# A change to a kernel

A Trainium2 kernel in raw Bass. Each change is traced through the code before it is run; then its result is given, and at the end why.

## The inputs

From the reference program:

~~~python
kernel_name = 'mk_adj_ffn_d2_adj_r2_b71f40'
~~~

The reference program's inputs, by name, type and shape:

~~~text
x: float32 [32, 256, 128]
adj: float32 [32, 256, 256]
L0_gnn_w_se: float32 [3, 128]
L0_gnn_b_se: float32 [3]
L0_gnn_conv1_w: float32 [128, 128, 1]
L0_gnn_bn1_g: float32 [128]
L0_gnn_bn1_b: float32 [128]
L0_gnn_bn1_m: float32 [128]
L0_gnn_bn1_v: float32 [128]
L0_gnn_conv2_w: float32 [128, 128, 17]
L0_gnn_bn2_g: float32 [128]
L0_gnn_bn2_b: float32 [128]
L0_gnn_bn2_m: float32 [128]
L0_gnn_bn2_v: float32 [128]
L0_gnn_w_msg: float32 [128, 128]
L0_gnn_b_msg: float32 [128]
L0_gnn_w_ih: float32 [384, 256]
L0_gnn_b_ih: float32 [384]
L0_gnn_w_hh: float32 [384, 128]
L0_gnn_b_hh: float32 [384]
L0_ffn_W_in: float32 [128, 644]
L0_ffn_conv_w: float32 [384, 4]
L0_ffn_conv_b: float32 [384]
L0_ffn_dt_bias: float32 [4]
L0_ffn_A_log: float32 [4]
L0_ffn_D: float32 [4]
L0_ffn_norm_w: float32 [256]
L0_ffn_W_out: float32 [256, 128]
L0_ffn_W_lin: float32 [128, 128]
L0_ffn_b_lin: float32 [128]
L1_gnn_weight: float32 [128, 128]
L1_gnn_bias: float32 [128]
L1_ffn_router_w: float32 [8, 128]
L1_ffn_w1: float32 [8, 341, 128]
L1_ffn_w2: float32 [8, 128, 341]
L1_ffn_w3: float32 [8, 341, 128]
~~~

## The kernel

This version passes the check below. Parts that the changes do not touch are left out, as marked.

~~~python
from contextlib import ExitStack
import concourse.bass as bass
from concourse import mybir
F32 = mybir.dt.float32
F32R = mybir.dt.float32r
ACT = mybir.ActivationFunctionType
ALU = mybir.AluOpType
AX = mybir.AxisListType
P = 128
BS = 32
N = 256
T = 4
G = 2
S = T * P
STEPS = BS * N // S
NT = STEPS * T
# ... lines 17 to 23 left out
    def live(self):
        return not isinstance(self.t, int) or 0 <= self.t < self.steps
# ... lines 26 to 34 left out
def need(eng, sem, count):
    if isinstance(count, int) and count <= 0:
        return
    eng.wait_ge(sem, count)
# ... lines 39 to 51 left out
class Phase:
# ... lines 53 to 58 left out
    def sb(self, name, shape, dt=F32):
        return self.ctx.enter_context(self.nc.sbuf_tensor(self.name + name, shape, dt))
    def pair(self, name, shape):
        return Pair(self.sb(name + "_hi", shape, F32R), self.sb(name + "_lo", shape, F32R))
    def psum(self, name, shape):
        return self.ctx.enter_context(self.nc.psum_tensor(self.name + name, shape, F32))
# ... lines 65 to 87 left out
def gnn_phase(nc, x_dram, adjT_dram, adj_dram, w, X, norm, eye):
    TAPS = 17
# ... lines 90 to 92 left out
    MS = M + EVEN - 1
# ... lines 94 to 97 left out
    with ExitStack() as ctx:
# ... lines 99 to 115 left out
        minus_half = sb("minus_half", [P, 4])
# ... lines 117 to 119 left out
        stats = sb("stats", [P, 2, T, 6])
# ... lines 121 to 126 left out
        xs = pair("xs", [P, 2, S])
# ... lines 128 to 130 left out
        hs = pair("hs", [P, G, MS])
# ... lines 132 to 178 left out
        stats_done, mv_done, veps_done, rstd_done = sem("stats_done"), sem("mv_done"), sem("veps_done"), sem("rstd_done")
# ... lines 180 to 187 left out
        dist_done, exp_done, masked, A_split = (sem(s) for s in ("dist_done", "exp_done", "masked", "A_split"))
        conv2_done, v_ready, xc_hi_f, xc_split = (sem(s) for s in ("conv2_done", "v_ready", "xc_hi_f", "xc_split"))
        nmp_done, nmp_hi, nmp_split = sem("nmp_done"), sem("nmp_hi"), sem("nmp_split")
        ghn_done, gh_ready, r_done, z_done, n_done = (sem(s) for s in ("ghn_done", "gh_ready", "r_done", "z_done", "n_done"))
        tr_ready, tz_ready, rg_ready, u_ready, tn_ready, d_ready, g_ready, hT_ready = (
            sem(s) for s in ("tr_ready", "tz_ready", "rg_ready", "u_ready", "tn_ready", "d_ready", "g_ready", "hT_ready"))
        back_done, x_updated = sem("back_done"), sem("x_updated")
# ... lines 195 to 218 left out
        def _(pool):
# ... lines 220 to 242 left out
            def body(s):
# ... lines 244 to 247 left out
                if isinstance(s.t, int) and s.t == 0:
                    pool.wait_ge(w_in[CONV2], 16)
                    taps = stages[CONV2][:].rearrange("p (k d) -> p k d", k=TAPS)
# ... lines 251 to 272 left out
        def _(act):
# ... lines 274 to 282 left out
            def body(s):
# ... lines 284 to 343 left out
                if b.live():
                    act.wait_ge(r_done, b.t + 1)
                    need(act, rg_ready, b.t)
                    act.activation(tr[:], p_r[:], ACT.Tanh, bias=scales[:, 4:5], scale=0.5).then_inc(tr_ready, 1)
                    act.wait_ge(z_done, b.t + 1)
                    need(act, g_ready, b.t)
                    act.activation(tz[:], p_z[:], ACT.Tanh, bias=scales[:, 5:6], scale=0.5).then_inc(tz_ready, 1)
                    act.wait_ge(u_ready, b.t + 1)
                    need(act, hT_ready, b.t)
                    act.activation(tn[:], n_arg[:], ACT.Tanh, bias=vecs[:, B_IH + 2:B_IH + 3]).then_inc(tn_ready, 1)
                if s.live():
                    act.wait_ge(dist_done, s.t + 1)
                    need(act, masked, s.t)
                    act.activation(E[:], p_dist[:], ACT.Exp).then_inc(exp_done, 1)
                    act.wait_ge(rows_in[s.p], 16 * (s.u + 1))
                    for j in range(T):
                        need(act, deg_done, T * s.t + j - 1)
                        act.activation(summed[:, j % 2], adj[:, s.p, j], ACT.Copy, accum_out=norm[:, 0, bass.ds(s.t * T + j, 1)]).then_inc(deg_done, 1)
            run_steps(act, body, 1)
        @block.vector
        def _(dve):
            def body(s):
# ... lines 366 to 379 left out
                if b.live():
                    dve.wait_ge(exp_done, b.t + 1)
                    dve.wait_ge(adj_in[b.p], 16 * (b.u + 1))
                    dve.tensor_tensor(Am[:], E[:], adjT[:, b.p], ALU.mult).then_inc(masked, 1)
                    dve.wait_ge(masked, b.t + 1)
# ... lines 385 to 409 left out
                if a.live():
                    dve.wait_ge(x_hi_f, 2 * (a.t + 1))
                    need(dve, n_done, a.t - 1)
                    dve.tensor_tensor(xs.lo[:, a.p], p_xT[:], xs.hi[:, a.p].bitcast(F32), ALU.subtract).then_inc(x_split, 1)
# ... lines 414 to 421 left out
                if c.live():
                    dve.wait_ge(back_done, c.t + 1)
                    xt = X[:, bass.ts(c.t, T), :].rearrange("p t d -> p (t d)")
                    dve.tensor_tensor(xt, xt, p_back, ALU.add).then_inc(x_updated, 1)
# ... lines 426 to 455 left out
                if b.live():
# ... lines 457 to 459 left out
                    if c.live():
                        dve.wait_ge(x_updated, c.t + 1)
                        need(dve, next_norm, c.t)
                    dve.scalar_tensor_tensor(out=v[:], in0=tr[:], scalar=1.0, in1=gh[:], op0=ALU.add, op1=ALU.mult).then_inc(rg_ready, 1)
                if c.live():
                    if not b.live():
                        dve.wait_ge(x_updated, c.t + 1)
                        need(dve, next_norm, c.t)
                    for j in range(T):
                        dve.bn_stats(next_stats[:, j, :], X[:, c.t * T + j, :]).then_inc(next_stats_done, 1)
# ... lines 470 to 476 left out
                if c.live():
                    if not b.live():
                        dve.wait_ge(next_stats_done, T * (c.t + 1))
                    for j in range(T):
                        dve.bn_aggr(next_mv[:, j, :], next_stats[:, j, :]).then_inc(next_mv_done, 1)
                    dve.wait_ge(next_mv_done, T * (c.t + 1))
                    dve.tensor_copy(norm[:, 1:3, bass.ds(c.t * T, T)], next_mv[:].rearrange("p t k -> p k t")).then_inc(next_norm, 1)
            run_steps(dve, body, 3)
        @block.tensor
        def _(pe):
            pe.wait_ge(eye_in, 16)
            def body(s):
# ... lines 489 to 560 left out
                if b.live():
                    pe.wait_ge(xc_split, b.t + 1)
                    pe.wait_ge(nmp_split, b.t + 1)
                    for k, (bank, done) in enumerate(((p_r, r_done), (p_z, z_done), (p_n, n_done))):
# ... lines 565 to 571 left out
HEADS = 4
HD = 64
DI = HEADS * HD
DS = 64
XBC = DI + 2 * DS
TAPS = 4
DT, NEG_CUM = 0, 1
def mamba_weights(nc, ctx, w):
    shapes = {
        "w_in": ([P, DI + XBC], w["W_in_zx"]),
        "w_outT": ([P, DI], w["W_outT"]),
# ... lines 583 to 585 left out
        "never": ([P, P], w["never"]),
        "b_lin": ([P, P], spread(w["b_lin"])),
    }
    return {name: (ctx.enter_context(nc.sbuf_tensor("m_" + name, shape, F32)), src) for name, (shape, src) in shapes.items()}
def mamba_phase(nc, w, next_weights, X, XT, table, norm, inv, cum_dram, eye):
# ... lines 591 to 597 stand in the diff
        w_in, w_outT, w_lin, vecs, D, never, b_lin = (next_weights[name][0] for name in ("w_in", "w_outT", "w_lin", "vecs", "D", "never", "b_lin"))
        w_dt = sb("w_dt", [P, SEQ_ROWS + P])
        per_row = sb("per_row", [P, 2])
        A_pos = sb("A_pos", [P, 1])
        ones_row = sb("ones_row", [P, N])
        dt_, dA, cum_ = (sb(s, [P, N]) for s in ("dt", "dA", "cum_rows"))
        w_out = sb("w_out", [P, 2, P])
        minus_half, ones, eps = sb("minus_half", [P, T]), sb("ones", [P, 1]), sb("eps", [P, 1])
        cum = sb("cum", [P, 2, HEADS, S])
        late = sb("late", [P, 2, HEADS, G, P])
        c_ = sb("c", [P, 2, 3, G, N])
        xs = sb("xs", [P, 3, 2, S])
        zs = sb("zs", [P, 3, 2, S])
        Bt, Ct = sb("Bt", [DS, 2, S]), sb("Ct", [DS, 2, S])
        xdt = sb("xdt", [P, 2, T, DI])
        dec = sb("dec", [P, G, HEADS, NB])
        W = sb("W", [P, 2, G, HEADS, NB])
        skip = sb("skip", [P, 2, P])
        y2 = sb("y2", [P, 2, 2, S])
        sq = sb("sq", [P, 2, S])
        sqs = sb("sqs", [P, S])
        ms, rs = sb("ms", [P, 2, T]), sb("rs", [P, 2, T])
        stats = sb("stats", [P, T, 6])
        xn = y2[:].rearrange("p a k s -> p (a k s)")[:, 0:3 * S].rearrange("p (b t d) -> p b t d", b=3, t=T)
        logs, rough, vr, vrr = (sqs[:, k * P:(k + 1) * P].rearrange("p (k t) -> p k t", k=2) for k in range(4))
        absu, e_, l_, u_ = (sq[:, k // 2, k % 2 * N:(k % 2 + 1) * N] for k in range(4))
        p_x = ph.psum("p_x", [P, 3, S])
        p_zY = ph.psum("p_zY", [P, 2, S])
        p_hG = ph.psum("p_hG", [P, 2, S])
# ... lines 627 to 632 stand in the diff
        p_turned = [bank.rearrange("p (c d) -> p c d", c=2) for bank in (p_hG[:, 0, 0:N], p_o[:, N:2 * N])]
        names = ("cleared rows_in next_loaded eps_ready ones_ready logs_done rough_done chain inv_ready xn_ready xT_done XT_ready dt_done A_ready "
                 "abs_ready e_ready l_ready u_ready dt_ready dA_ready cum_ready turned_done table_ready written "
                 "consts w2_done w2_ready x_done first_tap taps z_done zs_ready xs_ready B_ready C_ready xh_done xdt_ready G_done "
                 "masked first_late late_biased late_ready dec_ready W_ready Y_done y2_ready sq_ready sqs_ready ss_done ms_ready rs_ready out_done biased x_updated skip_ready stats_done mv_done")
# ... lines 638 to 647 stand in the diff
        def _(sp):
            sp.dma_start(per_row[:], w["dt_rows"]).then_inc(q["rows_in"], 16)
            sp.wait_ge(q["cleared"], 1)
            sp.dma_start(w_dt[:, SEQ_ROWS:P], w["W_dt"]).then_inc(q["rows_in"], 16)
            for dst, src in next_weights.values():
                sp.dma_start(dst[:], src).then_inc(q["next_loaded"], 16)
            sp.wait_ge(q["cum_ready"], 1)
            sp.dma_start(cum_dram.rearrange("h (j l) -> j h l", l=N), cum_[:]).then_inc(q["written"], 16)
# ... lines 656 to 662 stand in the diff
            pool.memset(eps[:], EPS).then_inc(q["eps_ready"], 1)
            pool.memset(w_dt[:], 0.0).then_inc(q["cleared"], 1)
            pool.memset(ones_row[:], 1.0).then_inc(q["ones_ready"], 1)
            pool.memset(minus_half[:], -0.5).then_inc(q["consts"], 1)
            pool.memset(ones[:], 1.0).then_inc(q["consts"], 1)
            pool.wait_ge(q["consts"], 2)
# ... lines 669 to 680 stand in the diff
                    pool.tensor_tensor(rows[:, :, :, 0], rows[:, :, :, 0], triangle, ALU.add).then_inc(q["masked"], 1)
                    if s:
                        pool.wait_ge(q["table_ready"], 4)
                        pool.tensor_tensor(late[:, s % 2], rows[:, :, :, 1], late_bias(s), ALU.add).then_inc(q["late_biased"], 1)
                        pool.wait_ge(q["late_biased"], s)
                        pool.tensor_tensor(late[:, s % 2], late[:, s % 2], triangle, ALU.add).then_inc(q["late_ready"], 1)
                    for half in range(2):
# ... lines 688 to 696 stand in the diff
            act.wait_ge(q["eps_ready"], 1)
            act.activation(logs[:], norm[:, 0:3:2], ACT.Ln, bias=eps[:, 0:1]).then_inc(q["logs_done"], 1)
            act.wait_ge(q["logs_done"], 1)
            act.activation(rough[:], logs[:], ACT.Exp, scale=-0.5).then_inc(q["rough_done"], 1)
            act.wait_ge(q["rows_in"], 16 * 2)
            act.activation(A_pos[:], per_row[:, 1:2], ACT.Exp).then_inc(q["A_ready"], 1)
            def first_taps(s):
                for k in range(3):
                    act.wait_ge(q["x_done"], 3 * s + k + 1)
                    last_tap = k * TAPS + TAPS - 1
                    act.activation(c_[:, s % 2, k], p_x[:, k].rearrange("p (g n) -> p g n", g=G), ACT.Identity, scale=vecs[:, last_tap:last_tap + 1],
                                   bias=vecs[:, 3 * TAPS + k:3 * TAPS + k + 1]).then_inc(q["first_tap"], 1)
            for s in range(STEPS):
# ... lines 710 to 712 left out
            act.activation(absu[:], p_dt, ACT.Abs, bias=per_row[:, 0:1]).then_inc(q["abs_ready"], 1)
            act.wait_ge(q["abs_ready"], 1)
            act.activation(e_[:], absu[:], ACT.Exp, scale=-1.0).then_inc(q["e_ready"], 1)
            act.wait_ge(q["e_ready"], 1)
            act.activation(l_[:], e_[:], ACT.Ln, bias=1.0).then_inc(q["l_ready"], 1)
            act.wait_ge(q["next_loaded"], 16 * len(next_weights))
            first_taps(0)
            act.wait_ge(q["w2_done"], 1)
            for k in range(2):
                act.activation(w_out[:, k, :], p_w2[:, k], ACT.Copy, scale=vecs[:, 15 + k:16 + k]).then_inc(q["w2_ready"], 1)
            pieces = table[:].rearrange("p (j c) k h -> p k c j h", c=2)
            act.wait_ge(q["turned_done"], 1)
# ... lines 725 to 771 stand in the diff
            dve.wait_ge(q["rough_done"], 1)
            dve.scalar_tensor_tensor(out=vr[:], in0=norm[:, 0:3:2], scalar=EPS, in1=rough[:], op0=ALU.add, op1=ALU.mult).then_inc(q["chain"], 1)
            dve.wait_ge(q["chain"], 1)
            dve.scalar_tensor_tensor(out=vrr[:], in0=vr[:], scalar=-0.5, in1=rough[:], op0=ALU.mult, op1=ALU.mult).then_inc(q["chain"], 1)
# ... lines 776 to 778 left out
            for s in range(STEPS):
                need(dve, q["xT_done"], s - 2)
                for j in range(T):
                    t = s * T + j
                    dve.tensor_scalar(xn[:, s % 3, j, :], X[:, t, :], norm[:, 1, t:t + 1], inv[:, 1, t:t + 1], ALU.subtract, ALU.mult).then_inc(q["xn_ready"], 1)
            def later_taps(s):
                for tap in range(TAPS - 1):
                    shift = TAPS - 1 - tap
                    for k in range(3):
                        if tap == 0:
                            dve.wait_ge(q["first_tap"], 3 * s + k + 1)
                        else:
                            dve.wait_ge(q["taps"], 9 * s + 3 * (tap - 1) + k + 1)
                        out = c_[:, s % 2, k, :, shift:]
                        x = p_x[:, k].rearrange("p (g n) -> p g n", g=G)[:, :, 0:N - shift]
                        dve.scalar_tensor_tensor(out=out, in0=x, scalar=vecs[:, k * TAPS + tap:k * TAPS + tap + 1], in1=out, op0=ALU.mult, op1=ALU.add).then_inc(q["taps"], 1)
            dve.wait_ge(q["next_loaded"], 16 * len(next_weights))
            for k in range(2):
                dve.tensor_scalar(skip[:, k], eye[:], D[:, k:k + 1], None, ALU.mult).then_inc(q["skip_ready"], 1)
# ... lines 798 to 802 left out
            dve.wait_ge(q["dt_ready"], 1)
            dve.wait_ge(q["A_ready"], 1)
            dve.tensor_scalar(dA[:], dt_[:], A_pos[:, 0:1], -1.0, ALU.mult, ALU.mult).then_inc(q["dA_ready"], 1)
            dve.wait_ge(q["dA_ready"], 1)
# ... lines 807 to 856 stand in the diff
                xT = XT[:, s * S:(s + 1) * S]
                for k in range(3):
                    pe.matmul(p_x[:, k], w_in[:, DI + k * P:DI + (k + 1) * P], xT, start=True, stop=True).then_inc(q["x_done"], 1)
            for i in range(STEPS + 1):
                s, b = i, i - 1
                if live(s):
                    pe.wait_ge(q["xn_ready"], T * (s + 1))
                    need(pe, q["XT_ready"], s - 2)
                    for j in range(T):
                        last = pe.transpose(p_xT[s % 3][:, j * P:(j + 1) * P], xn[:, s % 3, j, :], eye[:])
                    last.then_inc(q["xT_done"], 1)
                if live(b):
# ... lines 869 to 871 left out
                    for g in range(G):
                        j = b * G + g
                        last = pe.matmul(p_dt, w_dt[:, SEQ_ROWS - HEADS * j:SEQ_ROWS - HEADS * j + P], XT[:, j * N:(j + 1) * N], start=j == 0, stop=j == BS - 1)
# ... lines 875 to 881 left out
            pe.wait_ge(q["XT_ready"], STEPS)
            for k in range(2):
                last = pe.matmul(p_zY[:, k], w_in[:, k * P:(k + 1) * P], XT[:, 0:S], start=True, stop=True)
            last.then_inc(q["z_done"], 1)
            def turn(src, k):
                for c in range(2):
                    last = pe.transpose(p_turned[k][:, c], src[:, c * P:(c + 1) * P], eye[:])
                last.then_inc(q["turned_done"], 1)
# ... lines 890 to 898 stand in the diff
                    x_product(s)
                    if s == 1:
                        pe.wait_ge(q["cum_ready"], 1)
                        turn(cum_, NEG_CUM)
                    need(pe, q["zs_ready"], s)
                    need(pe, q["y2_ready"], s - 2)
                    for k in range(2):
                        last = pe.matmul(p_zY[:, k], w_in[:, k * P:(k + 1) * P], xT, start=True, stop=True)
# ... lines 907 to 959 stand in the diff
TOPK = 2
H = 341
HP = H + 1
CH = [(0, P), (P, P), (2 * P, H - 2 * P)]
PASS = NT + EX
RUN = PASS - 1
# ... lines 966 to 978 left out
def dispatch_phase(nc, w, X, norm, dinv, rows, source, words, filled, pad_at, nothing, experts, adjT_dram, sorted_dram, eye):
# ... lines 980 to 984 left out
    TG = GROUP * T
    PICK, DEST = TAKE, TAKE + 1
    KE = TOPK * EX
    END = STEPS + DEST + 1
    w1, w3, w2 = experts
    with ExitStack() as ctx:
        ph = Phase(nc, ctx, "c_")
        sb, sem = ph.sb, ph.sem
        weight, bias = sb("weight", [P, P]), sb("bias", [P, P])
        router, rev = sb("router", [P, EX]), sb("rev", [P, EX])
        before, ones = sb("before", [P, P]), sb("ones", [P, P])
# ... lines 996 to 1006 left out
        scale, shift = sb("scale", [P, 2, T]), sb("shift", [P, 2, T])
        eps = sb("eps", [P, 1])
        xs = sb("xs", [P, 2, T, P])
# ... lines 1010 to 1014 left out
        m1, m2, f1, f2, z, den, gate, e2 = (sb(s, [P, TG]) for s in ("m1", "m2", "f1", "f2", "z", "den", "gate", "e2"))
# ... lines 1016 to 1039 left out
        def live(s):
            return 0 <= s < STEPS
# ... lines 1042 to 1049 left out
        def _(sp):
            def load(i):
                sp.dma_start(adjT[:, i % ADJ], adjT_dram[i * G:(i + 1) * G].rearrange("g (a m) n -> m g a n", m=P)).then_inc(adjT_in[i % ADJ], 16)
            load(0)
            sp.dma_start(bias[:], spread(w["gcn_b"])).then_inc(q["bias_in"], 16)
# ... lines 1055 to 1078 left out
        def _(pool):
            pool.memset(ones[:], 1.0).then_inc(q["early"], 1)
            pool.memset(eps[:], EPS).then_inc(q["early"], 1)
# ... lines 1082 to 1090 left out
            for i in range(END + 1):
                for s in range(2 * i, min(2 * i + 2, STEPS)):
                    pool.wait_ge(q["xs_ready"], T * (i + 1))
                    tt = slice(s * T, (s + 1) * T)
                    pool.tensor_tensor(rows[:, tt, RES:RES + P], X[:, tt, :], bb, ALU.add).then_inc(q["biased"], 1)
# ... lines 1096 to 1112 left out
        def _(act):
            act.preload_act_table_set("natural_log_exp_and_others")
            act.wait_ge(q["early"], 2)
            act.activation(logs1[:], norm[:, 2], ACT.Ln, bias=eps[:, 0:1]).then_inc(q["logs1_done"], 1)
            act.wait_ge(q["logs1_done"], 1)
            act.activation(rough1[:], logs1[:], ACT.Exp, scale=-0.5).then_inc(q["rough1_done"], 1)
            for i in range(END):
                s, a, c, e, f = i - XS, i - AGG, i - NORM2, i - COPY2, i - TAKE
                if live(c):
                    act.wait_ge(q["mv2_done"], T * (c + 1))
                    need(act, q["rough_done"], c)
                    act.activation(logs[:], mv[:, c % 2, :, 1], ACT.Ln, bias=eps[:, 0:1]).then_inc(q["logs_done"], 1)
                    act.wait_ge(q["logs_done"], c + 1)
                    need(act, q["scale_ready"], c)
                    act.activation(rough[:], logs[:], ACT.Exp, scale=-0.5).then_inc(q["rough_done"], 1)
# ... lines 1128 to 1136 left out
                if live(s):
                    need(act, q["agg_done"], s - 1)
                    act.wait_ge(q["norm1_ready"], 2)
                    for j in range(T):
                        t = s * T + j
                        act.activation(xs[:, s % 2, j], X[:, t], ACT.Identity, bias=shift1[:, t:t + 1], scale=scale1[:, t:t + 1]).then_inc(q["xs_ready"], 1)
# ... lines 1143 to 1151 left out
                if live(c):
                    act.wait_ge(q["shift_ready"], c + 1)
                    for j in range(T):
                        t = c * T + j
                        act.activation(rows[:, t, XN:XN + P], rows[:, t, RES:RES + P], ACT.Identity, bias=shift[:, c % 2, j:j + 1], scale=scale[:, c % 2, j:j + 1]).then_inc(q["xn2_ready"], 1)
                n, half = group(i - PICK)
                if n is not None and half == GROUP - 1:
                    need(act, q["gates_ready"], 2 * n)
                    act.wait_ge(q["gaps_ready"], 2 * n + 1)
                    act.activation(ex[:], gap[:], ACT.Exp).then_inc(q["ex_ready"], 1)
                    act.wait_ge(q["gaps_ready"], 2 * n + 2)
                    act.activation(e2[:], m2[:], ACT.Exp).then_inc(q["ex_ready"], 1)
# ... lines 1164 to 1166 left out
        def _(dve):
# ... lines 1168 to 1181 left out
            dve.scalar_tensor_tensor(out=shift1[:], in0=norm[:, 1], scalar=-1.0, in1=scale1[:], op0=ALU.mult, op1=ALU.mult).then_inc(q["norm1_ready"], 1)
            for i in range(END):
                u, c = i - OUT, i - NORM2
                if live(c):
# ... lines 1186 to 1189 left out
                    dve.scalar_tensor_tensor(out=scale[:, c % 2], in0=vrr[:], scalar=1.5, in1=rough[:], op0=ALU.add, op1=ALU.mult).then_inc(q["scale_ready"], 1)
                    dve.wait_ge(q["scale_ready"], c + 1)
                    dve.scalar_tensor_tensor(out=shift[:, c % 2], in0=mv[:, c % 2, :, 0], scalar=-1.0, in1=scale[:, c % 2], op0=ALU.mult, op1=ALU.mult).then_inc(q["shift_ready"], 1)
                if live(u):
                    dve.wait_ge(q["biased"], u + 1)
                    dve.wait_ge(q["out_done"], u + 1)
# ... lines 1196 to 1201 left out
                    for j in range(T):
                        dve.wait_ge(q["updated"], u * T + j + 1)
                        dve.bn_stats(stats2[:, u % 2, j, :], rows[:, u * T + j, RES:RES + P]).then_inc(q["stats2_done"], 1)
# ... lines 1205 to 1315 left out
def expert_phase(nc, source, words, filled, pad_at, nothing, experts, sorted_dram, out_dram, eye):
# ... lines 1317 to 1320 left out
    with ExitStack() as ctx:
# ... lines 1322 to 1336 left out
        def live(t):
            return 0 <= t < TICKS and t % (RUN + DRAIN) < RUN
# ... lines 1339 to 1348 left out
        def _(sp):
            for t in filter(live, range(TICKS)):
# ... lines 1351 to 1359 left out
                if u == 0 and k:
                    real = sp.value_load(filled[0:1, 0:1], min_val=NT, max_val=RUN)
                    late = [p for p in range(XG) if sends(p, NT) < sends(p, RUN)]
# ... lines 1363 to 1461 left out
def build(nc, ins, out_dram, scratch):
    with ExitStack() as ctx:
        X = ctx.enter_context(nc.sbuf_tensor("x_tokens", [P, NT, P], F32))
        eye = ctx.enter_context(nc.sbuf_tensor("eye", [P, P], F32))
        norm = ctx.enter_context(nc.sbuf_tensor("norm", [P, 3, NT], F32))
# ... lines 1467 to 1469 left out
        with ExitStack() as table_ctx:
            XT = table_ctx.enter_context(nc.sbuf_tensor("xT_all", [P, NT * P], F32))
            table = table_ctx.enter_context(nc.sbuf_tensor("table", [P, NT, 2, HEADS], F32))
# ... lines 1473 to 1475 left out
        nothing = ctx.enter_context(nc.sbuf_tensor("nothing", [P, ROW], F32))
# ... lines 1477 to 1532 left out
    scratch = {"cum": nc.dram_tensor("cum_scratch", (HEADS, BS * N), F32, kind="Internal").ap(),
               "sorted0": nc.dram_tensor("sorted0_scratch", (ROWS, ROW), F32, kind="Internal").ap(),
               "sorted1": nc.dram_tensor("sorted1_scratch", (ROWS, ROW), F32, kind="Internal").ap()}
# ... lines 1536 to 1538 left out
~~~

## The check

Each version is built for the chip and then run in the instruction-level simulator with its race detector on. The run must end, and the outputs must be finite and agree with the reference within bounds. A version can fail by a data race, a semaphore race, a deadlock, NaN or inf, wrong values, a read of memory that it has not written, or a refusal by the build. The simulator fills memory that was never written with NaN and refuses most reads of bytes that still belong to an earlier tile. The race detector takes semaphore waits and drains, with what follows from them, as order. Queue order serves between TensorE's matmuls and transposes, except in the row-tile case below; on another engine it does not order a compute instruction's write after an earlier compute instruction's read, whatever the distance. It also counts as data races, when nothing orders them, two engines on one PSUM bank and 32-partition quadrant, reads included; two matmuls from different row tiles of one tiling mode into one bank and quadrant; and two Pool instructions in which different Q7 cores both read or both write the same 16 partitions, the cores being counted from each operand's start partition. A wait on an engine's compute instruction covers its earlier compute instructions. Most reads of SBUF or PSUM bytes last written under another tensor's name are refused, padding included.

## Change 1, to the kernel above

~~~diff
--- before.py
+++ after.py
@@ -591,7 +591,7 @@
     SILU, DEC, W_LAG, Y_LAG, GATED, OUT, UPDATE = 1, 1, 2, 2, 3, 4, 5
     NB = 3 * P
     SEQ_ROWS = P - HEADS
-    DECS = G * HEADS + 1
+    LATE = G * HEADS
     with ExitStack() as ctx:
         ph = Phase(nc, ctx, "m_")
         sb, sem = ph.sb, ph.sem
@@ -627,6 +627,9 @@
         p_o = ph.psum("p_o", [P, S])
         p_xh = p_hG[:].rearrange("p a b -> p (a b)").rearrange("p (t d) -> p t d", t=T)
         p_ss = p_zY[:, 0, 0:T]
+        p_last_o = {STEPS - 4: p_x[:, 2], STEPS - 3: p_o, STEPS - 2: p_x[:, 2], STEPS - 1: p_o}
+        p_last_ss = p_hG[:, 0, NB:NB + 4 * T].rearrange("p (o t) -> p o t", t=T)
+        p_last_Y = p_x[:, 0:2]
         p_xT = [p_hG[:, 0], p_hG[:, 1], p_zY[:, 0]]
         p_w2 = p_zY[:, 1, 0:2 * P].rearrange("p (k d) -> p k d", k=2)
         p_dt = p_o[:, 0:N]
@@ -638,10 +641,12 @@
         q = {s: sem(s) for s in names.split()}
         cum_in = [sem(f"cum_in{p}") for p in range(2)]
         block = ctx.enter_context(nc.Block())
-        END = STEPS + UPDATE
+        LAST = STEPS - 1
         triangle = never[:].rearrange("p (a b l) -> p a b l", a=1, b=1).broadcast_to([P, HEADS, G, P])
         def live(s):
             return 0 <= s < STEPS
+        def dec_count(s):
+            return 2 * LATE + (LATE + 1) * s
         def late_bias(s):
             return table[:, s * T + 1:s * T + T:2, NEG_CUM].rearrange("p g (h a) -> p h g a", a=1).broadcast_to([P, HEADS, G, P])
         @block.sync
@@ -656,7 +661,7 @@
             sp.wait_ge(q["next_loaded"], 16 * len(next_weights))
             sp.wait_ge(q["written"], 16)
             for s in range(STEPS):
-                need(sp, q["dec_ready"], DECS * (s - 1))
+                need(sp, q["dec_ready"], dec_count(s - 2) if s > 1 else 0)
                 sp.dma_start(cum[:, s % 2], cum_dram[:, s * S:(s + 1) * S].partition_broadcast(P)).then_inc(cum_in[s % 2], 16)
         @block.gpsimd
         def _(pool):
@@ -669,12 +674,18 @@
             pool.wait_ge(q["next_loaded"], 16 * len(next_weights))
             pool.wait_ge(q["xn_ready"], NT)
             bb = b_lin[:].rearrange("p (a d) -> p a d", a=1).broadcast_to([P, 2, P])
-            for i in range(END):
+            def half_squares(o):
+                pool.wait_ge(q["sq_ready"], o + 1)
+                need(pool, q["ss_done"], o)
+                pool.tensor_tensor(sqs[:], sq[:, 0], sq[:, 1], ALU.add).then_inc(q["sqs_ready"], 1)
+            def root(o):
+                need(pool, q["x_updated"], T * (o - 1))
+                pool.wait_ge(q["ms_ready"], o + 1)
+                pool.tensor_tensor(rs[:, o % 2], ms[:, o % 2], minus_half[:], ALU.pow).then_inc(q["rs_ready"], 1)
+            for i in range(STEPS):
                 s, o = i, i - OUT
                 if live(o):
-                    pool.wait_ge(q["sq_ready"], o + 1)
-                    need(pool, q["ss_done"], o)
-                    pool.tensor_tensor(sqs[:], sq[:, 0], sq[:, 1], ALU.add).then_inc(q["sqs_ready"], 1)
+                    half_squares(o)
                 if live(s):
                     pool.wait_ge(cum_in[s % 2], 16 * (s // 2 + 1))
                     rows = cum[:, s % 2].rearrange("p h (g b l) -> p h g b l", g=G, b=2)
@@ -688,9 +699,15 @@
                         xt = X[:, s * T + 2 * half:s * T + 2 * half + 2, :]
                         pool.tensor_tensor(xt, xt, bb, ALU.add).then_inc(q["biased"], 1)
                 if live(o):
-                    need(pool, q["x_updated"], T * (o - 1))
-                    pool.wait_ge(q["ms_ready"], o + 1)
-                    pool.tensor_tensor(rs[:, o % 2], ms[:, o % 2], minus_half[:], ALU.pow).then_inc(q["rs_ready"], 1)
+                    root(o)
+            half_squares(LAST - 3)
+            root(LAST - 3)
+            half_squares(LAST - 2)
+            root(LAST - 2)
+            half_squares(LAST - 1)
+            root(LAST - 1)
+            half_squares(LAST)
+            root(LAST)
         @block.scalar
         def _(act):
             act.preload_act_table_set("natural_log_exp_and_others")
@@ -725,47 +742,69 @@
             for c in range(2):
                 act.activation(pieces[:, DT, c], p_turned[DT][:, c].rearrange("p (j h) -> p j h", h=HEADS), ACT.Copy).then_inc(q["table_ready"], 1)
             act.preload_act_table(ACT.Silu)
-            for i in range(END):
+            def silus(d):
+                cc = c_[:, d % 2].rearrange("p k g n -> p k (g n)")
+                act.wait_ge(q["taps"], 9 * (d + 1))
+                need(act, q["Y_done"], d - 2)
+                need(act, q["xh_done"], d - 2)
+                act.activation(xs[:, d % 3], cc[:, 0:2], ACT.Silu).then_inc(q["xs_ready"], 1)
+                need(act, q["G_done"], d - 1)
+                act.activation(Bt[:, d % 2], cc[0:DS, 2], ACT.Silu).then_inc(q["B_ready"], 1)
+                act.activation(Ct[:, d % 2], cc[DS:P, 2], ACT.Silu).then_inc(q["C_ready"], 1)
+            def means(o, p_of):
+                act.wait_ge(q["ss_done"], o + 1)
+                need(act, q["rs_ready"], o - 1)
+                act.activation(ms[:, o % 2], p_of, ACT.Identity, scale=1.0 / DI, bias=eps[:, 0:1]).then_inc(q["ms_ready"], 1)
+            def decays(d):
+                act.wait_ge(q["table_ready"], 4)
+                act.wait_ge(q["masked"], d + 1)
+                need(act, q["W_ready"], 2 * d)
+                for g in range(G):
+                    for h in range(HEADS):
+                        act.activation(dec[:, g, h, 0:N], cum[:, d % 2, h, g * N:(g + 1) * N], ACT.Exp,
+                                       bias=table[:, d * T + 2 * g, NEG_CUM, h:h + 1]).then_inc(q["dec_ready"], 1)
+                if d:
+                    act.wait_ge(q["late_ready"], d)
+                    act.activation(dec[:, :, :, N:NB], late[:, d % 2].rearrange("p h g l -> p g h l"), ACT.Exp).then_inc(q["dec_ready"], 1)
+                else:
+                    act.wait_ge(q["first_late"], 1)
+                    for g in range(G):
+                        for h in range(HEADS):
+                            act.activation(dec[:, g, h, N:NB], late[:, 0, h, g], ACT.Exp,
+                                           bias=table[:, 2 * g + 1, NEG_CUM, h:h + 1]).then_inc(q["dec_ready"], 1)
+            def squares(y):
+                need(act, q["sqs_ready"], y)
+                act.wait_ge(q["y2_ready"], y + 1)
+                act.activation(sq[:], y2[:, y % 2], ACT.Square).then_inc(q["sq_ready"], 1)
+            for i in range(STEPS):
                 s, d, y, o = i, i - DEC, i - GATED, i - OUT
                 if live(d):
-                    cc = c_[:, d % 2].rearrange("p k g n -> p k (g n)")
-                    act.wait_ge(q["taps"], 9 * (d + 1))
-                    need(act, q["Y_done"], d - 2)
-                    need(act, q["xh_done"], d - 2)
-                    act.activation(xs[:, d % 3], cc[:, 0:2], ACT.Silu).then_inc(q["xs_ready"], 1)
-                    need(act, q["G_done"], d - 1)
-                    act.activation(Bt[:, d % 2], cc[0:DS, 2], ACT.Silu).then_inc(q["B_ready"], 1)
-                    act.activation(Ct[:, d % 2], cc[DS:P, 2], ACT.Silu).then_inc(q["C_ready"], 1)
-                if live(s):
-                    need(act, q["C_ready"], s - 1)
-                    if s:
-                        first_taps(s)
-                    act.wait_ge(q["z_done"], s + 1)
-                    need(act, q["y2_ready"], s - 2)
-                    act.activation(zs[:, s % 3], p_zY[:], ACT.Silu).then_inc(q["zs_ready"], 1)
+                    silus(d)
+                need(act, q["C_ready"], s - 1)
+                if s:
+                    first_taps(s)
+                act.wait_ge(q["z_done"], s + 1)
+                need(act, q["y2_ready"], s - 2)
+                act.activation(zs[:, s % 3], p_zY[:], ACT.Silu).then_inc(q["zs_ready"], 1)
                 if live(o):
-                    act.wait_ge(q["ss_done"], o + 1)
-                    need(act, q["rs_ready"], o - 1)
-                    act.activation(ms[:, o % 2], p_ss, ACT.Identity, scale=1.0 / DI, bias=eps[:, 0:1]).then_inc(q["ms_ready"], 1)
+                    means(o, p_ss)
                 if d == 0:
                     act.wait_ge(q["turned_done"], 2)
                     for c in range(2):
                         act.activation(pieces[:, NEG_CUM, c], p_turned[NEG_CUM][:, c].rearrange("p (j h) -> p j h", h=HEADS), ACT.Copy, scale=-1.0).then_inc(q["table_ready"], 1)
                 if live(d):
-                    act.wait_ge(q["table_ready"], 4)
-                    act.wait_ge(q["masked"], d + 1)
-                    need(act, q["W_ready"], 2 * d)
-                    for g in range(G):
-                        for h in range(HEADS):
-                            act.activation(dec[:, g, h, 0:N], cum[:, d % 2, h, g * N:(g + 1) * N], ACT.Exp,
-                                           bias=table[:, d * T + 2 * g, NEG_CUM, h:h + 1]).then_inc(q["dec_ready"], 1)
-                    act.wait_ge(q["first_late"], 2)
-                    need(act, q["late_ready"], d)
-                    act.activation(dec[:, :, :, N:NB], late[:, d % 2].rearrange("p h g l -> p g h l"), ACT.Exp).then_inc(q["dec_ready"], 1)
+                    decays(d)
                 if live(y):
-                    need(act, q["sqs_ready"], y)
-                    act.wait_ge(q["y2_ready"], y + 1)
-                    act.activation(sq[:], y2[:, y % 2], ACT.Square).then_inc(q["sq_ready"], 1)
+                    squares(y)
+            silus(LAST)
+            decays(LAST)
+            means(LAST - 3, p_last_ss[:, 0])
+            squares(LAST - 2)
+            means(LAST - 2, p_last_ss[:, 1])
+            squares(LAST - 1)
+            means(LAST - 1, p_last_ss[:, 2])
+            squares(LAST)
+            means(LAST, p_last_ss[:, 3])
         @block.vector
         def _(dve):
             dve.wait_ge(q["eps_ready"], 1)
@@ -807,50 +846,66 @@
             dve.wait_ge(q["ones_ready"], 1)
             dve.tensor_tensor_scan(out=cum_[:], data0=ones_row[:], data1=dA[:], initial=0.0, op0=ALU.mult, op1=ALU.add).then_inc(q["cum_ready"], 1)
             later_taps(0)
-            for i in range(END):
+            def gate(y, p_from):
+                dve.wait_ge(q["Y_done"], y + 1)
+                dve.wait_ge(q["zs_ready"], y + 1)
+                need(dve, q["out_done"], y - 1)
+                need(dve, q["sq_ready"], y - 1)
+                dve.tensor_tensor(y2[:, y % 2], p_from, zs[:, y % 3], ALU.mult).then_inc(q["y2_ready"], 1)
+            def scan_matrix(v):
+                dve.wait_ge(q["dec_ready"], dec_count(v))
+                dve.wait_ge(q["G_done"], v + 1)
+                need(dve, q["Y_done"], v - 1)
+                for g in range(G):
+                    gm = p_hG[:, g, 0:NB].rearrange("p (a n) -> p a n", a=1).broadcast_to([P, HEADS, NB])
+                    dve.tensor_tensor(W[:, v % 2, g], dec[:, g], gm, ALU.mult).then_inc(q["W_ready"], 1)
+            def scaled_x(d):
+                dve.wait_ge(q["table_ready"], 2)
+                dve.wait_ge(q["xh_done"], d + 1)
+                need(dve, q["Y_done"], d - 1)
+                dt = table[:, d * T:(d + 1) * T, DT].rearrange("p t (h a) -> p t h a", a=1).broadcast_to([P, T, HEADS, HD])
+                dve.tensor_tensor(xdt[:, d % 2].rearrange("p t (h e) -> p t h e", h=HEADS), p_xh.rearrange("p t (h e) -> p t h e", h=HEADS), dt, ALU.mult).then_inc(q["xdt_ready"], 1)
+            def update(u, p_from):
+                dve.wait_ge(q["rs_ready"], u + 1)
+                dve.wait_ge(q["biased"], 2 * (u + 1))
+                dve.wait_ge(q["out_done"], u + 1)
+                for j in range(T):
+                    xt = X[:, u * T + j, :]
+                    dve.scalar_tensor_tensor(out=xt, in0=p_from[:, j * P:(j + 1) * P], scalar=rs[:, u % 2, j:j + 1], in1=xt,
+                                             op0=ALU.mult, op1=ALU.add).then_inc(q["x_updated"], 1)
+                for j in range(T):
+                    dve.wait_ge(q["x_updated"], u * T + j + 1)
+                    dve.bn_stats(stats[:, j], X[:, u * T + j, :]).then_inc(q["stats_done"], 1)
+                for j in range(T):
+                    dve.wait_ge(q["stats_done"], u * T + j + 1)
+                    dve.bn_aggr(norm[:, 1:3, u * T + j], stats[:, j]).then_inc(q["mv_done"], 1)
+            for i in range(STEPS):
                 s, d, v, y, u = i, i - DEC, i - W_LAG, i - GATED, i - UPDATE
                 if live(y):
-                    dve.wait_ge(q["Y_done"], y + 1)
-                    dve.wait_ge(q["zs_ready"], y + 1)
-                    need(dve, q["out_done"], y - 1)
-                    need(dve, q["sq_ready"], y - 1)
-                    dve.tensor_tensor(y2[:, y % 2], p_zY[:], zs[:, y % 3], ALU.mult).then_inc(q["y2_ready"], 1)
+                    gate(y, p_zY[:])
                 if live(v):
-                    dve.wait_ge(q["dec_ready"], DECS * (v + 1))
-                    dve.wait_ge(q["G_done"], v + 1)
-                    need(dve, q["Y_done"], v - 1)
-                    for g in range(G):
-                        gm = p_hG[:, g, 0:NB].rearrange("p (a n) -> p a n", a=1).broadcast_to([P, HEADS, NB])
-                        dve.tensor_tensor(W[:, v % 2, g], dec[:, g], gm, ALU.mult).then_inc(q["W_ready"], 1)
+                    scan_matrix(v)
                 if live(u):
-                    dve.wait_ge(q["rs_ready"], u + 1)
-                    dve.wait_ge(q["biased"], 2 * (u + 1))
-                    dve.wait_ge(q["out_done"], u + 1)
-                    for j in range(T):
-                        xt = X[:, u * T + j, :]
-                        dve.scalar_tensor_tensor(out=xt, in0=p_o[:, j * P:(j + 1) * P], scalar=rs[:, u % 2, j:j + 1], in1=xt,
-                                                 op0=ALU.mult, op1=ALU.add).then_inc(q["x_updated"], 1)
-                    for j in range(T):
-                        dve.wait_ge(q["x_updated"], u * T + j + 1)
-                        dve.bn_stats(stats[:, j], X[:, u * T + j, :]).then_inc(q["stats_done"], 1)
-                    for j in range(T):
-                        dve.wait_ge(q["stats_done"], u * T + j + 1)
-                        dve.bn_aggr(norm[:, 1:3, u * T + j], stats[:, j]).then_inc(q["mv_done"], 1)
-                if live(s) and s:
+                    update(u, p_o)
+                if s:
                     later_taps(s)
                 if live(d):
-                    dve.wait_ge(q["table_ready"], 2)
-                    dve.wait_ge(q["xh_done"], d + 1)
-                    need(dve, q["Y_done"], d - 1)
-                    dt = table[:, d * T:(d + 1) * T, DT].rearrange("p t (h a) -> p t h a", a=1).broadcast_to([P, T, HEADS, HD])
-                    dve.tensor_tensor(xdt[:, d % 2].rearrange("p t (h e) -> p t h e", h=HEADS), p_xh.rearrange("p t (h e) -> p t h e", h=HEADS), dt, ALU.mult).then_inc(q["xdt_ready"], 1)
+                    scaled_x(d)
                 if d == 0:
                     dve.wait_ge(cum_in[0], 16)
                     rows = cum[:, 0].rearrange("p h (g b l) -> p h g b l", g=G, b=2)
                     dve.tensor_tensor(late[:, 0], rows[:, :, :, 1], triangle, ALU.add).then_inc(q["first_late"], 1)
-                    dve.wait_ge(q["first_late"], 1)
-                    dve.wait_ge(q["table_ready"], 4)
-                    dve.tensor_tensor(late[:, 0], late[:, 0], late_bias(0), ALU.add).then_inc(q["first_late"], 1)
+            gate(LAST - 2, p_zY[:])
+            scan_matrix(LAST - 1)
+            update(LAST - 4, p_o)
+            scaled_x(LAST)
+            scan_matrix(LAST)
+            gate(LAST - 1, p_zY[:])
+            update(LAST - 3, p_last_o[LAST - 3])
+            update(LAST - 2, p_last_o[LAST - 2])
+            gate(LAST, p_last_Y)
+            update(LAST - 1, p_last_o[LAST - 1])
+            update(LAST, p_last_o[LAST])
         @block.tensor
         def _(pe):
             def x_product(s):
@@ -890,9 +945,50 @@
             pe.wait_ge(q["dt_ready"], 1)
             turn(dt_, DT)
             pe.wait_ge(q["consts"], 2)
-            for i in range(END):
+            def gated_product(o, p_to):
+                pe.wait_ge(q["y2_ready"], o + 1)
+                for j in range(T):
+                    for k in range(2):
+                        last = pe.matmul(p_to[:, j * P:(j + 1) * P], y2[:, o % 2, k, j * P:(j + 1) * P], w_out[:, k, :], start=k == 0, stop=k == 1)
+                last.then_inc(q["out_done"], 1)
+            def square_sums(o, p_to):
+                pe.wait_ge(q["sqs_ready"], o + 1)
+                for j in range(T):
+                    last = pe.matmul(p_to[:, j:j + 1], sqs[:, j * P:(j + 1) * P], ones[:], start=True, stop=True)
+                last.then_inc(q["ss_done"], 1)
+            def turned_x(d):
+                need(pe, q["W_ready"], 2 * d)
+                pe.wait_ge(q["xs_ready"], d + 1)
+                for j in range(T):
+                    for k in range(2):
+                        last = pe.transpose(p_xh[:, j, k * P:(k + 1) * P], xs[:, d % 3, k, j * P:(j + 1) * P], eye[:])
+                last.then_inc(q["xh_done"], 1)
+            def scan(v, p_to):
+                pe.wait_ge(q["W_ready"], 2 * (v + 1))
+                pe.wait_ge(q["xdt_ready"], v + 1)
+                pe.wait_ge(q["xs_ready"], v + 1)
+                pe.wait_ge(q["skip_ready"], 2)
+                for g in range(G):
+                    for h in range(HEADS):
+                        k, p0 = h // 2, h % 2 * HD
+                        hs = slice(h * HD, (h + 1) * HD)
+                        l0 = g * N
+                        pe.matmul(p_to[p0:p0 + HD, k, l0:l0 + N], skip[:, k, p0:p0 + HD], xs[:, v % 3, k, l0:l0 + N], start=True, stop=False)
+                        pe.matmul(p_to[p0:p0 + HD, k, l0:l0 + N], xdt[:, v % 2, 2 * g, hs], W[:, v % 2, g, h, 0:N], start=False, stop=False)
+                        last = pe.matmul(p_to[p0:p0 + HD, k, l0 + P:l0 + N], xdt[:, v % 2, 2 * g + 1, hs], W[:, v % 2, g, h, N:NB], start=False, stop=True)
+                last.then_inc(q["Y_done"], 1)
+            def state_product(d):
+                pe.wait_ge(q["xdt_ready"], d + 1)
+                pe.wait_ge(q["B_ready"], d + 1)
+                pe.wait_ge(q["C_ready"], d + 1)
+                for g in range(G):
+                    l0 = g * N
+                    pe.matmul(p_hG[:, g, 0:N], Bt[:, d % 2, l0:l0 + P], Ct[:, d % 2, l0:l0 + N], start=True, stop=True)
+                    last = pe.matmul(p_hG[:, g, N:NB], Bt[:, d % 2, l0 + P:l0 + N], Ct[:, d % 2, l0 + P:l0 + N], start=True, stop=True)
+                last.then_inc(q["G_done"], 1)
+            for i in range(STEPS):
                 s, d, v, o = i, i - DEC, i - Y_LAG, i - OUT
-                if live(s) and s:
+                if s:
                     xT = XT[:, s * S:(s + 1) * S]
                     need(pe, q["taps"], 9 * s)
                     need(pe, q["first_tap"], 3 * s)
@@ -907,53 +1003,38 @@
                     last.then_inc(q["z_done"], 1)
                 if live(o):
                     need(pe, q["x_updated"], T * o)
-                    pe.wait_ge(q["y2_ready"], o + 1)
-                    for j in range(T):
-                        for k in range(2):
-                            last = pe.matmul(p_o[:, j * P:(j + 1) * P], y2[:, o % 2, k, j * P:(j + 1) * P], w_out[:, k, :], start=k == 0, stop=k == 1)
-                    last.then_inc(q["out_done"], 1)
-                    pe.wait_ge(q["zs_ready"], min(s + 1, STEPS))
-                    need(pe, q["y2_ready"], min(s - 2, STEPS))
-                    pe.wait_ge(q["sqs_ready"], o + 1)
-                    for j in range(T):
-                        last = pe.matmul(p_ss[:, j:j + 1], sqs[:, j * P:(j + 1) * P], ones[:], start=True, stop=True)
-                    last.then_inc(q["ss_done"], 1)
+                    gated_product(o, p_o)
+                    pe.wait_ge(q["zs_ready"], s + 1)
+                    square_sums(o, p_ss)
                 if live(d):
                     if d == 0:
                         pe.wait_ge(q["table_ready"], 2)
-                    need(pe, q["W_ready"], 2 * d)
-                    pe.wait_ge(q["xs_ready"], d + 1)
-                    for j in range(T):
-                        for k in range(2):
-                            last = pe.transpose(p_xh[:, j, k * P:(k + 1) * P], xs[:, d % 3, k, j * P:(j + 1) * P], eye[:])
-                    last.then_inc(q["xh_done"], 1)
+                    turned_x(d)
                 if live(v):
-                    pe.wait_ge(q["zs_ready"], min(s + 1, STEPS))
+                    pe.wait_ge(q["zs_ready"], s + 1)
                     need(pe, q["y2_ready"], v)
                     if live(o):
                         pe.wait_ge(q["ms_ready"], o + 1)
-                    pe.wait_ge(q["W_ready"], 2 * (v + 1))
-                    pe.wait_ge(q["xdt_ready"], v + 1)
-                    pe.wait_ge(q["xs_ready"], v + 1)
-                    pe.wait_ge(q["skip_ready"], 2)
-                    for g in range(G):
-                        for h in range(HEADS):
-                            k, p0 = h // 2, h % 2 * HD
-                            hs = slice(h * HD, (h + 1) * HD)
-                            l0 = g * N
-                            pe.matmul(p_zY[p0:p0 + HD, k, l0:l0 + N], skip[:, k, p0:p0 + HD], xs[:, v % 3, k, l0:l0 + N], start=True, stop=False)
-                            pe.matmul(p_zY[p0:p0 + HD, k, l0:l0 + N], xdt[:, v % 2, 2 * g, hs], W[:, v % 2, g, h, 0:N], start=False, stop=False)
-                            last = pe.matmul(p_zY[p0:p0 + HD, k, l0 + P:l0 + N], xdt[:, v % 2, 2 * g + 1, hs], W[:, v % 2, g, h, N:NB], start=False, stop=True)
-                    last.then_inc(q["Y_done"], 1)
+                    scan(v, p_zY)
                 if live(d):
-                    pe.wait_ge(q["xdt_ready"], d + 1)
-                    pe.wait_ge(q["B_ready"], d + 1)
-                    pe.wait_ge(q["C_ready"], d + 1)
-                    for g in range(G):
-                        l0 = g * N
-                        pe.matmul(p_hG[:, g, 0:N], Bt[:, d % 2, l0:l0 + P], Ct[:, d % 2, l0:l0 + N], start=True, stop=True)
-                        last = pe.matmul(p_hG[:, g, N:NB], Bt[:, d % 2, l0 + P:l0 + N], Ct[:, d % 2, l0 + P:l0 + N], start=True, stop=True)
-                    last.then_inc(q["G_done"], 1)
+                    state_product(d)
+            pe.wait_ge(q["taps"], 9 * STEPS)
+            gated_product(LAST - 3, p_last_o[LAST - 3])
+            turned_x(LAST)
+            pe.wait_ge(q["x_updated"], T * (LAST - 3))
+            gated_product(LAST - 2, p_last_o[LAST - 2])
+            state_product(LAST)
+            square_sums(LAST - 3, p_last_ss[:, 0])
+            pe.wait_ge(q["y2_ready"], LAST - 1)
+            scan(LAST - 1, p_zY)
+            square_sums(LAST - 2, p_last_ss[:, 1])
+            scan(LAST, p_last_Y)
+            pe.wait_ge(q["x_updated"], T * (LAST - 2))
+            gated_product(LAST - 1, p_last_o[LAST - 1])
+            square_sums(LAST - 1, p_last_ss[:, 2])
+            pe.wait_ge(q["x_updated"], T * (LAST - 1))
+            gated_product(LAST, p_last_o[LAST])
+            square_sums(LAST, p_last_ss[:, 3])
 BF16 = mybir.dt.bfloat16
 I32 = mybir.dt.int32
 EX = 8
~~~

### Trace

1. Hunks in order.
   - `DECS` becomes `LATE` = G*HEADS = 8.
   - New PSUM views: `p_last_o` (`p_x[:, 2]` and `p_o`), `p_last_ss` (`p_hG[:, 0, 384:400]`), `p_last_Y` (`p_x[:, 0:2]`).
   - `END` becomes `LAST` = 15 (STEPS = 16); `dec_count(s)` = 16 + 9s.
   - SP: threshold for refilling `cum`.
   - Pool: loop cut to 16 trips, with `half_squares`/`root` for o = 12..15 in a tail.
   - ACT: loop cut, helpers, tail; the first `late` block is exponentiated with a per-head bias.
   - DVE: loop cut, helpers, tail; the second `first_late` instruction is gone.
   - PE: loop cut, helpers, tail with new target banks.

2. `dec_ready` counts. `decays(0)` posts G*HEADS = 8 increments and then, in its `else` arm, 8 more: 16. Each later `decays` posts 8 + 1 = 9. `dec_count(0)` = 16 and `dec_count(15)` = 151, which match. SP waits `dec_count(s - 2)` before refilling `cum[:, s % 2]`: 16 at s = 2, 25 at s = 3. The last reader of each slot is covered.

3. Does the biased first block compute the same value? The old code added `late_bias(0)`, that is `table[:, 1:4:2, NEG_CUM]`, tokens 1 and 3. The new one passes `bias=table[:, 2 * g + 1, NEG_CUM, h:h + 1]`, tokens 1 and 3 as well. An activation computes func(scale*in + bias), so the values agree. `late[:, 0]` is written once by DVE, and ACT waits `first_late` >= 1. Pool rewrites that slot at s = 2 only after `cum_in[0]` reaches 32, which follows dec_count(0). `late_ready` stands at d after pool step d, as awaited.

4. Where the shortened loops stop, at i = 15. PE has done `x_product(15)`, `gated_product(11)`, `square_sums(11)`, `turned_x(14)`, `scan(13)` and `state_product(14)`. DVE has done `gate(12)`, `scan_matrix(13)`, `update(10)`, `later_taps(15)` and `scaled_x(14)`. ACT has done `silus(14)`, `means(11)`, `decays(14)` and `squares(12)`. Pool has done `root(11)`. The tails resume at exactly the next index of each helper.

   One removed wait is `need(pe, q["y2_ready"], min(s - 2, STEPS))` before the square sums. In the loop the same threshold stands earlier, before z, as `need(pe, q["y2_ready"], s - 2)`.

5. PE tail, first item: `pe.wait_ge(q["taps"], 9 * STEPS)` = 144, then `gated_product(12)` into `p_x[:, 2]`. Readers of that bank are the taps, which are covered, and ACT `first_taps(15)`. DVE awaited `first_tap` before each tap, so the latter is covered through DVE. The wait closes the reuse of all three `p_x` banks, `scan(15, p_last_Y)` included.

6. `turned_x(15)` waits `W_ready` 30: `scan_matrix(14)` has read `p_hG`. Then `x_updated` 48 means `update(11)` has read `p_o`, so `gated_product(13)` may use it. `state_product(15)` waits `xdt_ready` 16, so `scaled_x(15)` has read `p_xh`. It writes `p_hG[:, 0, 0:384]` and `p_hG[:, 1, 0:384]`, and its last matmul raises `G_done` to 16.

7. Next on PE is `square_sums(LAST - 3, p_last_ss[:, 0])`, writing `p_hG[:, 0, 384:388]` on all 128 partitions. This is the first of the two banks just filled. Its only wait is `pe.wait_ge(q["sqs_ready"], o + 1)` = 13. Who else touches that bank then? `scan_matrix(15)` on DVE waits `dec_ready` 151, `G_done` 16 and `Y_done` 14, then reads `p_hG[:, g, 0:NB]`. For g = 0 those are columns 0..383 of the same bank. The bytes are disjoint, but the bank and the quadrants are shared.

8. Is there an order by another path? First, write after read: PE would need `W_ready` 31 or something implying it.
   - `sqs_ready` 13 comes from `half_squares(12)`, which waits `sq_ready` 13 and `ss_done` 12.
   - `sq_ready` 13 comes from ACT `squares(12)`, inside the loop, on `y2_ready` 13 = `gate(12)`. That stands in DVE's loop, well before `scan_matrix(15)`.
   - PE's own earlier waits reach `xdt_ready` 16, which is `scaled_x(15)`, the DVE instruction just before `scan_matrix(15)`.

   None of them implies the read has finished.

9. The other direction: does the DVE read follow the PE write? `G_done` 16 is posted by the matmul before `square_sums(12)`, so it does not cover it. `dec_ready` 151 comes from `decays(15)`, which ACT runs before `means(12)` and which waits `W_ready` 30, not `ss_done`. `Y_done` 14 is `scan(13)`, earlier still. Nothing orders the pair either way. The Trainium skill's PSUM page says that a TensorE write and a VectorE read on one bank and quadrant collide even at different columns, and that PSUM has to be guarded by bank. Disjoint columns do not help here.

10. The same bank meets a third engine. ACT `means(12, p_last_ss[:, 0])` waits only `ss_done` 13 and `rs_ready` 11, so it too can read bank `p_hG[:, 0]` beside `scan_matrix(15)`. `square_sums(13)` waits `sqs_ready` 14, which also does not depend on `scan_matrix(15)`; `scan(14)` before it waits only `W_ready` 30. The first PE instruction that waits for `W_ready` 32 is `scan(15)`.

11. Among the square sums themselves: could `square_sums(13)` meet `means(12)`? Pool runs `root(12)`, which waits `ms_ready` 13, before `half_squares(13)`, and PE waits for the latter. That pair is ordered, and the same holds for 14 and 15.

12. Is there a cycle in the tails? `gate(13)` needs `Y_done` 14 and `out_done` 12, both from the loop. `update(12)` needs `rs_ready` 13, through `ss_done` 13, which waits on nothing later. `gate(14)` needs `scan(14)`, `out_done` 13 and `sq_ready` 13. `gate(15)` needs `out_done` 14 and `sq_ready` 14. `gated_product(14)` needs `x_updated` 52 from `update(12)`, and `gated_product(15)` needs 56 from `update(13)`. All are satisfiable in the printed order, so no deadlock appears. Each update reads the bank that its product wrote: 12 and 14 `p_x[:, 2]`, 13 and 15 `p_o`.

13. Weighing: counts, values and slot reuse hold, and the tails end. The one fault is the missing order between `square_sums(12)` on PE and `scan_matrix(15)` on DVE in bank `p_hG[:, 0]`, with `means(12)` on ACT as a further party. The waits leave the pair unordered on every run, so the detector should report a PSUM bank conflict. The forecast is a data race.

Verdict before the run: it fails with a data race (chance of passing: 4 in 100).

### Result

The version failed with a data race.

~~~text
PsumBankConflict: PSUM bank conflict (core 0): DVE READ(m_p_hG) and the earlier PE WRITE(m_p_hG) both use PSUM bank 5, partitions 0-31, and nothing orders them: the earlier instruction is PE instruction #3226 and engine DVE is only synchronized with PE instructions through #3222.
Prior Instruction I-5586 :  PE Matmult out=[dt.float32@m_p_hG_set+387:[[1024, 128], [1, 1]]] in=[dt.float32@m_ones_set:[[1, 128], [1, 1]], dt.float32@m_sqs_set+384:[[512, 128], [1, 128]]] start_tensor_calc=True stop_tensor_calc=True tile_size=(128, 128) tile_position=(0, 0)  update:S[m_ss_done]++1
Current Instruction I-4270 : DVE TensorTensor wait:S[m_Y_done]>=14 out=[dt.float32@m_W_set+3072:[[6144, 128], [1, 1536]]] in=[dt.float32@m_dec_set:[[3072, 128], [1, 1536]], dt.float32@m_p_hG_set:[[1024, 128], [0, 4], [1, 384]]] op=AluOpType.mult  update:S[m_W_ready]++1
~~~

## Trying a fix

Steps 7 to 9 found this: #3222 is the last matmul of `state_product(15)`, #3226 the fourth of `square_sums(12)` (`p_hG+387`), and the DVE read with `Y_done` >= 14 is `scan_matrix(15)`, g = 0. PE has to wait for `W_ready` 32 first.

~~~diff
--- before.py
+++ after.py
@@ -1025,4 +1025,5 @@
             gated_product(LAST - 2, p_last_o[LAST - 2])
             state_product(LAST)
+            pe.wait_ge(q["W_ready"], 2 * STEPS)
             square_sums(LAST - 3, p_last_ss[:, 0])
             pe.wait_ge(q["y2_ready"], LAST - 1)
~~~

`W_ready` 32 means both reads of `scan_matrix(15)` are over before PE writes the sums; `means(12)` follows through `ss_done` 13. The new risk is a cycle, but `scan_matrix(15)` needs only `dec_ready` 151, `G_done` 16 and `Y_done` 14, and DVE's earlier tail items need nothing from `square_sums(12)`. `decays(15)` precedes `means(12)` on ACT. The other bank handovers recount well; what remains is a fault in a part not printed. Chance of passing: 92 in 100.

The patched version passed the check.

The run confirms that the wait closes the reported pair, with no deadlock; the patched version was not run on a chip. It cures the fault. For the bank of the sums `W_ready` 31 would do, so 32 also waits for the g = 1 read. It gives up the overlap of sum 12, and of `scan(14)` behind it, with `scan_matrix(15)`; moving wait and sum below `scan(14)` would likely keep the latter, untried.

## Why change 1 failed

The deciding rule, in the message and on the Trainium skill's PSUM page, is that two engines on one bank and quadrant need an order even at disjoint columns. In the kernel before the change every sum used `p_ss` in `p_zY`, behind `zs_ready` and `y2_ready`. A chip is exposed too: where the accesses overlap, the PSUM page gives `PSUM_COLLISION` and mostly wrong reads.

The trace in hindsight. The forecast was right, and steps 7 to 9 decided it. One false clause, in step 10: "`scan(14)` before it waits only `W_ready` 30". `scan` also waits `xdt_ready` 15, `xs_ready` 15 and `skip_ready` 2, and `y2_ready` 14 stands before it; none of these follows `scan_matrix(15)`, so the conclusion holds. The further conflicts of step 10, `means(12)` and `square_sums(13)` against `scan_matrix(15)`, were not reported, since the run stopped at the first. The patched version has neither: both come after the new wait, `means(12)` through `ss_done` 13 and `square_sums(13)` in PE's order.

To carry over. When a change moves a PSUM result into spare columns of another bank, list every other engine that uses the same quadrants of that bank, and find for each of its accesses a wait, or an order that follows from one; free columns are not enough.
